# Modulated LayerNorm attention block with output projection and low-rank experts

A Trainium2 kernel in raw Bass, and a series of changes to it. Each change is traced through the code, then its result is given.

The kernel runs in three stages, `project`, `attend` and `finish`, each with its own SBUF and PSUM tensors, semaphores and one block of five engine streams. `project` normalises and modulates `x` in halves of 256 rows, splits activations and weights into a high and a low part, and writes Q, K and V to DRAM. `attend` takes 16 steps per batch and head group: the tensor engine forms transposed scores with the row maximum as three extra rows, the scalar engine writes exponentials into the slots of `p_t`, and the vector engine divides numerator by denominator. `finish` passes each 128-row tile through the output projection, a second LayerNorm and routed low-rank experts, with the engines working at different lags. Within a block, semaphore counts order the transfers between engines and the reuse of slots.

## The inputs

The reference program's inputs, by name, type and shape:

~~~text
L0_attn_x: float32 [4, 1024, 1024]
L0_attn_wq_w: float32 [1024, 1024]
L0_attn_wq_b: float32 [1024]
L0_attn_wk_w: float32 [1024, 256]
L0_attn_wk_b: float32 [256]
L0_attn_wv_w: float32 [1024, 256]
L0_attn_wv_b: float32 [256]
L0_attn_wo_w: float32 [1024, 1024]
L0_attn_wo_b: float32 [1024]
L0_ffn_router_w: float32 [4, 1024]
L0_ffn_A: float32 [4, 16, 1024]
L0_ffn_B: float32 [4, 1024, 16]
L0_c: float32 [4, 1024]
L0_wmod: float32 [1024, 6144]
~~~

## The kernel

This version passes the check below. Parts that the changes do not touch are left out, as marked.

~~~python
from contextlib import ExitStack
import concourse.bass as bass
from concourse import mybir
ALU = mybir.AluOpType
ACT = mybir.ActivationFunctionType
F32 = mybir.dt.float32
F32R = mybir.dt.float32r
BF16 = mybir.dt.bfloat16
AX_X = mybir.AxisListType.X
P = 128
EPS = 1e-5
GATE_FLOOR = 0.25
def is_int(i, value):
    return isinstance(i, int) and i == value
def adaln_block(nc, x, w_q, w_k, w_v, w_o, b_q, b_k, b_v, b_o, lora_in, lora_out, c_t, w_mod, ident_in, earlier_in, out):
    NTOK, D = x.shape
    NB = c_t.shape[2]
    S = NTOK // NB
    KT = D // P
    NKV = w_k.shape[1]
    HD = 32
    REP = D // NKV
    G = NKV // HD
    E = 4
    R = lora_out.shape[0] // E
    BLK = 512
    NBLK = NTOK // BLK
    KVT = NKV // P
    assert S == 2 * BLK and REP * HD == P and KT == 8 and NBLK == 8 and G == 8
    NIT = NB * G
    q_hi_d = nc.dram_tensor("q_hi_d", (NIT, P, S), F32, kind="Internal").ap()
    q_lo_d = nc.dram_tensor("q_lo_d", (NIT, P, S), F32, kind="Internal").ap()
    k_hi_d = nc.dram_tensor("k_hi_d", (NIT * HD, S), F32, kind="Internal").ap()
    k_lo_d = nc.dram_tensor("k_lo_d", (NIT * HD, S), F32, kind="Internal").ap()
    v_d = nc.dram_tensor("v_d", (NIT, P, S // P, HD), F32, kind="Internal").ap()
    att_d = nc.dram_tensor("att_d", (NIT, P, S), F32, kind="Internal").ap()
    mod_raw_d = nc.dram_tensor("mod_raw_d", (4, NB, D), F32, kind="Internal").ap()
    mod_gate_d = nc.dram_tensor("mod_gate_d", (4, NB, D), F32, kind="Internal").ap()
    with ExitStack() as whole:
        def keep(name, shape, dt):
            return whole.enter_context(nc.sbuf_tensor(name, shape, dt))
# ... lines 42 to 48 left out
def project(nc, x, w_q, w_k, w_v, b_q, b_k, b_v, c_t, w_mod, ident_in, ident,
            q_hi_d, q_lo_d, k_hi_d, k_lo_d, v_d, mod_raw_d, mod_gate_d):
    NTOK, D = x.shape
    NB = c_t.shape[2]
    KT = D // P
    NKV = w_k.shape[1]
    KVT = NKV // P
    HD = 32
    G = NKV // HD
    NW = D + 2 * NKV
    BLK = 512
    HALF = 256
    HT = HALF // P
    QG, KG, VG = KT, KVT, BLK // P
    NG = QG + KG + VG
    QK = QG + KG
    SLOTS = 4
    MOD_CHUNKS = 2 * KT
    W_CHUNKS = 2 * KT
    OBANKS = 4
    NBLK = NTOK // BLK
    PREPARE = {-1: [("fetch", 0)], 0: [("stats", 0)], 1: [("norm", 0)], 2: [("turn", 0, 0), ("turn", 0, 1)],
# ... lines 71 to 74 left out
    MODULATE = {-1: [("rows", 0)], 3: [("mod", 0), ("rows", 1)], 11: [("mod", 1)]}
    FIRST = [ev for hf in range(2) for ev in
# ... lines 77 to 93 left out
    with ExitStack() as ctx:
        def sb(name, shape, dt):
            return ctx.enter_context(nc.sbuf_tensor(name, shape, dt))
        def sem(name):
            return ctx.enter_context(nc.semaphore(name))
# ... lines 99 to 126 left out
        t_ps = ctx.enter_context(nc.psum_tensor("t_ps", [P, 2, 512], F32))
        o_ps = ctx.enter_context(nc.psum_tensor("o_ps", [P, OBANKS, 512], F32))
        m_ps = ctx.enter_context(nc.psum_tensor("m_ps", [P, 512], F32))
# ... lines 130 to 140 left out
        xn_ready = sem("xn_ready")
        waited = sem("waited")
        ln_step = sem("ln_step")
        turned = sem("turned")
# ... lines 145 to 158 left out
        with nc.Block() as block:
            @block.sync
            def _(sp):
                def fetch(half):
                    sp.wait_ge(turned, half * KT)
                    sp.dma_start(xn[:, :, :], x[bass.ds(half * HALF, HALF), :].rearrange("(t p) d -> p t d", p=P))\
                      .then_inc(x_in, 16)
# ... lines 166 to 169 left out
                sp.dma_start(bias_v[:, :], b_v.partition_broadcast(P)).then_inc(small_in, 16)
                fetch(0)
                for ch in range(MOD_CHUNKS):
                    if ch >= SLOTS:
                        sp.wait_ge(stage_used, ch - SLOTS + 1)
                    sp.dma_start(stage[:, ch % SLOTS, :].rearrange("p (k n) -> p k n", k=KT),
                                 w_mod_t[:, :, ch * P:(ch + 1) * P]).then_inc(stage_in[ch % SLOTS], 16)
                for ch in range(W_CHUNKS):
                    slot = ch % SLOTS
                    if ch < SLOTS:
                        sp.wait_ge(stage_used, MOD_CHUNKS - SLOTS + ch + 1)
                    else:
                        if ch == SLOTS:
                            fetch(1)
                        sp.wait_ge(w_lo_done, ch - SLOTS + 1)
                    rows = slice((ch // 2) * P, (ch // 2 + 1) * P)
                    if ch % 2 == 0:
                        sp.dma_start(stage[:, slot, :], w_q[rows, :]).then_inc(stage_in[slot], 16)
                    else:
                        sp.dma_start(stage[:, slot, 0:NKV], w_k[rows, :]).then_inc(stage_in[slot], 16)
                        sp.dma_start(stage[:, slot, NKV:2 * NKV], w_v[rows, :]).then_inc(stage_in[slot], 16)
                sp.wait_ge(w_lo_done, W_CHUNKS)
                def do(i, b, par, evs, vec):
                    cols = slice(par * BLK, (par + 1) * BLK)
                    for ev in evs:
                        if ev[0] == "fetch":
                            fetch(i * 2 + (2 + ev[1]))
                        elif ev[0] == "group" and ev[1] < QK:
                            g = ev[1]
                            if g < QG:
                                dst_hi = q_hi_d.rearrange("i p s -> (i p) s")
                                dst_lo = q_lo_d.rearrange("i p s -> (i p) s")
                                rows = bass.ds(b * (G * P) + g * P, P)
                            else:
# ... lines 204 to 215 left out
                        elif ev[0] == "rows":
                            sp.wait_ge(stage_used, vec * (2 * SLOTS) + (MOD_CHUNKS + ev[1] * SLOTS))
                            for s in range(SLOTS):
                                sp.dma_start(stage[:, s, :],
                                             w_mod_t[:, ev[1] * SLOTS + s, bass.ds(vec * D + 2 * D, D)])\
                                  .then_inc(stage_in[s], 16)
                        elif ev == ("mod", 1):
# ... lines 223 to 235 left out
            def _(act):
                act.wait_ge(small_in, 80)
                nc.scalar.activation(ce[:, :, :], cs[:, :, :], ACT.Exp, scale=-1.0).then_inc(c_exp, 1)
                count = [0] * SLOTS
                def weights():
                    for ch in range(W_CHUNKS):
                        slot, kt = ch % SLOTS, ch // 2
                        count[slot] += 16 if ch % 2 == 0 else 32
                        act.wait_ge(stage_in[slot], 16 * MOD_CHUNKS // SLOTS + count[slot])
                        cols = slice(0, D) if ch % 2 == 0 else slice(D, NW)
                        nc.scalar.copy(w_hi[:, kt, cols], stage[:, slot, 0:cols.stop - cols.start])\
                          .then_inc(w_hi_done, 1)
                def do(i, b, par, evs, vec):
                    for ev in evs:
                        if ev[0] == "stats":
                            half = i * 2 + (2 + ev[1])
                            act.wait_ge(stats_done, half + 1)
                            nc.scalar.activation(std[:, :], mv[:, :, 1], ACT.Sqrt, bias=eps[:, 0:1])\
                              .then_inc(std_done, 1)
                        elif ev[0] == "turn":
                            hf, kt = ev[1:]
                            tile = i * (2 * KT) + ((2 + hf) * KT + kt)
                            if kt == 0 and hf == 0 and not is_int(i, -1):
                                act.wait_ge(o_ready, i * NG)
                            act.wait_ge(h_ready, tile + 1)
                            nc.scalar.copy(h_hi[:, 1 - par, kt, hf * HALF:(hf + 1) * HALF], h_f[:, kt % 2, :])\
                              .then_inc(h_hi_done, 1)
                        elif ev[0] == "group" and ev[1] < QK:
                            g = ev[1]
                            act.wait_ge(o_taken, i * NG + (g + 1))
                            act.wait_ge(qk_out[g % 2], i * (32 * QK // 2) + 32 * (g // 2))
                            nc.scalar.copy(o_hi[:, g % 2, :], o_f[:, g % 2, :]).then_inc(o_hi_done, 1)
                do(-1, -1, 1, FIRST, None)
                weights()
                blocks(act, do)
            @block.gpsimd
            def _(pool):
                def weights():
                    for ch in range(W_CHUNKS):
                        slot, kt = ch % SLOTS, ch // 2
                        cols = slice(0, D) if ch % 2 == 0 else slice(D, NW)
                        pool.wait_ge(w_hi_done, ch + 1)
                        nc.gpsimd.tensor_tensor(w_lo[:, kt, cols], stage[:, slot, 0:cols.stop - cols.start],
                                                w_hi[:, kt, cols].bitcast(F32), ALU.subtract).then_inc(w_lo_done, 1)
                def do(i, b, par, evs, vec):
                    for ev in evs:
                        if ev[0] == "turn":
                            hf, kt = ev[1:]
                            tile = i * (2 * KT) + ((2 + hf) * KT + kt)
                            cols = slice(hf * HALF, (hf + 1) * HALF)
                            pool.wait_ge(h_hi_done, tile + 1)
                            nc.gpsimd.tensor_tensor(h_lo[:, 1 - par, kt, cols], h_f[:, kt % 2, :],
                                                    h_hi[:, 1 - par, kt, cols].bitcast(F32), ALU.subtract)\
                              .then_inc(h_lo_done, 1)
                        elif ev[0] == "group" and ev[1] < QK:
                            g = ev[1]
                            pool.wait_ge(o_hi_done, i * QK + (g + 1))
                            nc.gpsimd.tensor_tensor(o_lo[:, g % 2, :], o_f[:, g % 2, :],
                                                    o_hi[:, g % 2, :].bitcast(F32), ALU.subtract)\
                              .then_inc(o_lo_done, 1)
                do(-1, -1, 1, FIRST, None)
                weights()
                blocks(pool, do)
            @block.vector
            def _(dve):
# ... lines 301 to 310 left out
                def do(i, b, par, evs, vec):
                    for ev in evs:
                        if ev[0] == "stats":
# ... lines 314 to 319 left out
                            dve.wait_ge(ln_step, half * 2 + 1)
                            dve.sem_inc(waited, 1)
                            for t in range(HT):
                                last = nc.vector.bn_aggr(mv[:, t, :], stats[:, t, :, :].rearrange("p c s -> p (c s)"))
# ... lines 324 to 364 left out
                        elif ev == ("mod", 1):
                            dve.wait_ge(stage_used, vec * (2 * SLOTS) + (MOD_CHUNKS + 2 * SLOTS))
                            dve.wait_ge(row_out, vec * (16 * 8))
                            nc.vector.tensor_copy(mrow[:, :], m_ps[:, 0:HALF]).then_inc(row_step, 1)
# ... lines 369 to 381 left out
            def _(pe):
                pe.wait_ge(c_done, 1)
                for ch in range(MOD_CHUNKS):
                    pe.wait_ge(stage_in[ch % SLOTS], 16 * (ch // SLOTS + 1))
                    w = stage[:, ch % SLOTS, :].rearrange("p (k n) -> p k n", k=KT)
                    for kt in range(KT):
# ... lines 388 to 390 left out
                def do(i, b, par, evs, vec):
                    for ev in evs:
# ... lines 393 to 422 left out
                        elif ev[0] == "mod":
                            part = ev[1]
                            if part == 0 and not (is_int(vec, 0)):
                                pe.wait_ge(row_ready, vec)
                            for s in range(SLOTS):
                                pe.wait_ge(stage_in[s], vec * 32 + (stage_base[s] + 16 * (part + 1)))
                                for j in range(4):
                                    last = nc.tensor.matmul(m_ps[32 * j:32 * j + 32, 0:HALF],
                                                            c_rep[:, part * SLOTS + s, :],
                                                            stage[:, s, j * HALF:(j + 1) * HALF],
                                                            start=(part == 0 and s == 0),
                                                            stop=(part == 1 and s == SLOTS - 1))
                                last.then_inc(stage_used, 1)
                stage_base = [16 * MOD_CHUNKS // SLOTS + sum(16 if ch % 2 == 0 else 32 for ch in range(W_CHUNKS)
                                                             if ch % SLOTS == s) for s in range(SLOTS)]
                do(-1, -1, 1, FIRST, None)
                pe.wait_ge(w_lo_done, W_CHUNKS)
                blocks(pe, do)
def attend(nc, w_o, ident, wo_hi, wo_lo, q_hi_d, q_lo_d, k_hi_d, k_lo_d, v_d, att_d):
    NIT, _, S = q_hi_d.shape
    HD = 32
    REP = P // HD
    KT = w_o.shape[0] // P
    D = w_o.shape[1]
    SCALE = float(HD) ** -0.5
    QW = 512
    NQW = S // QW
    NKT = S // P
    STEPS = NQW * NKT
    TILES = STEPS * REP
    STACK = 3 * HD
    ROWS = STACK + 3
    PT = 4
    LATE = 3
    ring = []
    for j in range(REP):
        for t in range(NKT):
            if j and t == LATE:
                ring.append(("m", j - 1))
            ring.append(("s", j, t))
    ring.append(("m", REP - 1))
    NRING = len(ring)
    PLAN = {s: [] for s in range(STEPS)}
    per_step = [3, 3, 3, 3, 3, 4, 3, 3, 3, 3, 4]
    at = 0
# ... lines 468 to 472 left out
    with ExitStack() as ctx:
        def sb(name, shape, dt):
            return ctx.enter_context(nc.sbuf_tensor(name, shape, dt))
        def ps(name, shape):
            return ctx.enter_context(nc.psum_tensor(name, shape, F32))
        def sem(name):
            return ctx.enter_context(nc.semaphore(name))
        q_st = sb("q_st", [ROWS, 2, REP, S], F32R)
        k_st = sb("k_st", [ROWS, 2, S], F32R)
        v_sb = sb("v_sb", [P, 2, NKT, HD], F32)
        p_t = sb("p_t", [P, PT, REP, QW], F32)
        ones = sb("ones", [P, HD], F32)
        ident_b = sb("ident_b", [P, P], BF16)
        mx = sb("mx", [P, 2, NKT], F32)
        rest1 = sb("rest1", [P, NKT], F32)
        rest2 = sb("rest2", [P, NKT], F32)
        m_parts = sb("m_parts", [P, 2, NKT, P], BF16)
        num_sb = sb("num_sb", [P, QW], F32)
        den_sb = sb("den_sb", [P, QW], F32)
# ... lines 492 to 526 left out
        def s_count(r):
            return sum(e[0] == "s" for e in ring[:r])
        def m_count(r):
            return sum(e[0] == "m" for e in ring[:r])
        NS, NM = s_count(NRING), m_count(NRING)
        with nc.Block() as block:
            @block.sync
            def _(sp):
                def load_qk(it, u):
                    for row, src in ((0, q_hi_d), (1, q_lo_d), (2, q_hi_d)):
                        sp.dma_start(q_st[row * HD:(row + 1) * HD, u, :, :].bitcast(F32),
                                     src.rearrange("i (j d) s -> (i j) d s", d=HD)[bass.ds(it * REP, REP)]
                                     .rearrange("j d s -> d j s")).then_inc(qk_in[u], 16)
                    for row, src in ((0, k_hi_d), (1, k_hi_d), (2, k_lo_d)):
                        sp.dma_start(k_st[row * HD:(row + 1) * HD, u, :].bitcast(F32), src[bass.ds(it * HD, HD), :])\
                          .then_inc(qk_in[u], 16)
                def load_v(it, u):
                    sp.dma_start(v_sb[:, u, :, :], v_d.rearrange("i p t c -> (i p) t c")[bass.ds(it * P, P)])\
                      .then_inc(v_in[u], 16)
                def store(half, par, it):
                    sp.wait_ge(a_ready, half + 1)
                    sp.dma_start(att_d.rearrange("i p s -> (i p) s")[bass.ds(it * P, P), par * QW:(par + 1) * QW],
                                 a_sb[:, par, :]).then_inc(a_out[par], 16)
                load_qk(0, 0)
                load_v(0, 0)
                load_qk(1, 1)
                def do(it, u, first, more):
                    if not first:
                        store(it * 2 - 1, 1, it - 1)
                    if more:
                        if not first:
                            sp.wait_ge(pv_done, it * STEPS)
                        load_v(it + 1, 1 - u)
                    store(it * 2, 0, it)
                    if more and not is_int(it, NIT - 2):
                        sp.wait_ge(st_ready, it * TILES + TILES)
                        load_qk(it + 2, u)
                iterations(sp, do)
                store(2 * NIT - 1, 1, NIT - 1)
                for u in range(2):
                    sp.wait_ge(a_out[u], 16 * NIT)
            @block.gpsimd
            def _(pool):
                nc.gpsimd.memset(ones[:, :], 1.0)
                nc.gpsimd.memset(m_parts[:, :, :, :], 0.0)
                nc.gpsimd.tensor_copy(ident_b[:, :], ident[:, :]).then_inc(consts, 1)
                def split(n):
                    for u in range(2):
                        if not is_int(n, 0):
                            pool.wait_ge(wo_lo_done, n * 2)
                        pool.dma_start(wo_st[:, u, :], w_o[bass.ds(n * (2 * P) + u * P, P), :]).then_inc(wo_in[u], 16)
                    for u in range(2):
                        pool.wait_ge(wo_in[u], n * 16 + 16)
                        hi = wo_hi[:, bass.ds(n * 2 + u, 1), :].rearrange("p k n -> p (k n)")
                        lo = wo_lo[:, bass.ds(n * 2 + u, 1), :].rearrange("p k n -> p (k n)")
                        nc.gpsimd.tensor_copy(hi, wo_st[:, u, :]).then_inc(wo_hi_done, 1)
                        pool.wait_ge(wo_hi_done, n * 2 + (u + 1))
                        nc.gpsimd.tensor_tensor(lo, wo_st[:, u, :], hi.bitcast(F32), ALU.subtract)\
                          .then_inc(wo_lo_done, 1)
                split(0)
                with pool.Fori(1, KT // 2) as n:
                    split(n)
            @block.scalar
            def _(act):
                def put(it, u, r):
                    j = ring[r][1]
                    if j == 0 and not is_int(it, 0) and not is_int(it, 1):
                        act.wait_ge(st_ready, it * TILES - TILES)
                    act.wait_ge(m_ready, it * NM + (j + 1))
                    nc.scalar.copy(q_st[STACK:ROWS, u, j, :], s_ps[STACK:ROWS, r % 2, :]).then_inc(m_put, 1)
                for r in range(NRING):
                    if ring[r][0] == "m":
                        put(0, 0, r)
                def take_num(half):
                    act.wait_ge(pv_done, half * NKT + NKT)
                    if not is_int(half, 0):
                        act.wait_ge(a_ready, half)
                    nc.scalar.copy(num_sb[:, :], num_ps[:, :]).then_inc(num_taken, 1)
                def do(it, u, first, more):
                    for s in range(STEPS):
                        if s % NKT == 1 and not (first and s == 1):
                            take_num(it * 2 + (s // NKT - 1))
                        if not (first and s < PT):
                            act.wait_ge(pv_done, it * STEPS + (s - PT + 1))
                        for j in range(REP):
                            tile = it * TILES + (s * REP + j)
                            act.wait_ge(st_ready, tile + 1)
                            nc.scalar.activation(p_t[:, s % PT, j, :], st_ps[:, j % 2, :], ACT.Exp, scale=SCALE)\
                              .then_inc(exp_done, 1)
                        if more:
                            for r in PLAN[s]:
                                if ring[r][0] == "m":
                                    put(it + 1, 1 - u, r)
                iterations(act, do)
                take_num(2 * NIT - 1)
            @block.vector
            def _(dve):
                nc.vector.memset(k_st[STACK:ROWS, :, :].bitcast(F32), 1.0).then_inc(consts, 1)
                dve.wait_ge(consts, 2)
                def entry(it, u, r):
                    if ring[r][0] != "s":
                        return
                    j, t = ring[r][1:]
                    dve.wait_ge(s_ready, it * NS + (j * NKT + t + 1))
                    nc.vector.tensor_reduce(mx[:, j % 2, t:t + 1], s_ps[:, r % 2, :], AX_X, ALU.max)\
                      .then_inc(max_done, 1)
                    if t < NKT - 1:
                        return
                    dve.wait_ge(max_done, it * NS + (j * NKT + t + 1))
                    if not (is_int(it, 0) and j < 2):
                        dve.wait_ge(m_ready, it * NM + (j - 1))
                    part = [m_parts[:, j % 2, :, STACK + n] for n in range(3)]
                    base = it * (4 * REP) + 4 * j
                    nc.vector.tensor_scalar(part[0], mx[:, j % 2, :], -1.0, None, ALU.mult).then_inc(m_step, 1)
                    dve.wait_ge(m_step, base + 1)
                    nc.vector.scalar_tensor_tensor(rest1[:, :], mx[:, j % 2, :], -1.0, part[0], ALU.mult,
                                                   ALU.subtract).then_inc(m_step, 1)
                    dve.wait_ge(m_step, base + 2)
                    nc.vector.tensor_copy(part[1], rest1[:, :]).then_inc(m_step, 1)
                    dve.wait_ge(m_step, base + 3)
                    nc.vector.tensor_tensor(rest2[:, :], rest1[:, :], part[1], ALU.subtract).then_inc(m_step, 1)
                    dve.wait_ge(m_step, base + 4)
                    nc.vector.tensor_copy(part[2], rest2[:, :]).then_inc(m_made, 1)
                for r in range(NRING):
                    entry(0, 0, r)
                def divide(half, par):
                    dve.wait_ge(pv_done, half * NKT + NKT)
                    nc.vector.tensor_copy(den_sb[:, :], den_ps[:, :]).then_inc(den_taken, 1)
                    dve.wait_ge(den_taken, half + 1)
                    nc.vector.reciprocal(rden[:, :], den_sb[:, :]).then_inc(rden_done, 1)
                    dve.wait_ge(rden_done, half + 1)
                    dve.wait_ge(num_taken, half + 1)
                    if not (is_int(half, 0) or is_int(half, 1)):
                        dve.wait_ge(a_out[par], (half - par) * 8)
                    nc.vector.tensor_tensor(a_sb[:, par, :], num_sb[:, :], rden[:, :], ALU.mult).then_inc(a_ready, 1)
                def do(it, u, first, more):
                    for s in range(STEPS):
                        if s % NKT == 1 and not (first and s == 1):
                            divide(it * 2 + (s // NKT - 1), (s // NKT - 1) % 2)
                        if more:
                            for r in PLAN[s]:
                                entry(it + 1, 1 - u, r)
                iterations(dve, do)
                divide(2 * NIT - 1, 1)
            @block.tensor
            def _(pe):
                pe.wait_ge(consts, 2)
                def entry(it, u, r):
                    if r >= 2:
                        before = r - 2
                        kind, s_n, m_n = ring[before][0], s_count(before) + 1, m_count(before) + 1
                        if kind == "s":
                            pe.wait_ge(max_done, it * NS + s_n)
                        else:
                            pe.wait_ge(m_put, it * NM + m_n)
                    elif not is_int(it, 0):
                        if r == 0:
                            pe.wait_ge(max_done, it * NS)
                        else:
                            pe.wait_ge(m_put, it * NM)
                    if ring[r][0] == "s":
                        j, t = ring[r][1:]
                        if r == 0:
                            pe.wait_ge(qk_in[u], (it - u) * 48 + 96)
                        for n in range(NQW):
                            last = nc.tensor.matmul(s_ps[:, r % 2, n * QW:(n + 1) * QW],
                                                    q_st[0:STACK, u, j, t * P:(t + 1) * P],
                                                    k_st[0:STACK, u, n * QW:(n + 1) * QW], start=True, stop=True)
                        last.then_inc(s_ready, 1)
                    else:
                        j = ring[r][1]
                        pe.wait_ge(m_made, it * NM + (j + 1))
                        for t in range(NKT):
                            last = nc.tensor.matmul(s_ps[:, r % 2, t * P:(t + 1) * P], m_parts[:, j % 2, t, :],
                                                    ident_b[:, :], start=True, stop=True)
                        last.then_inc(m_ready, 1)
                for r in range(NRING):
                    entry(0, 0, r)
                def scores(it, u, s, j):
                    tile = it * TILES + (s * REP + j)
                    if not (is_int(it, 0) and s == 0 and j < 2):
                        pe.wait_ge(exp_done, tile - 1)
                    if s == 0:
                        pe.wait_ge(m_put, it * NM + (j + 1))
                    half, kt = s // NKT, s % NKT
                    nc.tensor.matmul(st_ps[:, j % 2, :], k_st[:, u, kt * P:(kt + 1) * P],
                                     q_st[:, u, j, half * QW:(half + 1) * QW], start=True, stop=True)\
                      .then_inc(st_ready, 1)
# ... lines 715 to 732 left out
                def do(it, u, first, more):
                    for s in range(STEPS):
                        plan = PLAN[s] if more else []
                        prev = (it, u, s - 1) if s else (it - 1, 1 - u, STEPS - 1)
                        scores(it, u, s, 0)
                        scores(it, u, s, 1)
                        if plan:
                            entry(it + 1, 1 - u, plan[0])
                        if not (first and s == 0):
                            add(*prev, "num")
                        if len(plan) > 3:
                            entry(it + 1, 1 - u, plan[3 - 2])
                        scores(it, u, s, 2)
                        scores(it, u, s, 3)
                        for r in plan[2 if len(plan) > 3 else 1:][:1]:
                            entry(it + 1, 1 - u, r)
                        if not (first and s == 0):
                            add(*prev, "den")
                        for r in plan[3 if len(plan) > 3 else 2:]:
                            entry(it + 1, 1 - u, r)
# ... lines 753 to 755 left out
def finish(nc, x, b_o, lora_in, lora_out, earlier_in, ident, wo_hi, wo_lo, att_d, mod_raw_d, mod_gate_d, out):
    NTOK, D = x.shape
    KT = D // P
    NB = mod_raw_d.shape[1]
    G = att_d.shape[0] // NB
    E = 4
    ER = lora_out.shape[0]
    R = ER // E
    LORA_SCALE = 4.0
    NT = NTOK // P
    TPB = NT // NB
    HW = 512
    XR = 8
    with ExitStack() as ctx:
        def sb(name, shape, dt):
            return ctx.enter_context(nc.sbuf_tensor(name, shape, dt))
        def ps(name, shape):
            return ctx.enter_context(nc.psum_tensor(name, shape, F32))
        def sem(name):
            return ctx.enter_context(nc.semaphore(name))
# ... lines 776 to 814 left out
        MID_T = slice(P, 2 * P)
# ... lines 816 to 828 left out
        xn_ready = sem("xn2_ready")
        waited = sem("waited2")
        waited_pe = sem("waited_pe")
        turned = sem("turned2")
        h_ready = sem("h2_ready")
# ... lines 834 to 843 left out
        TABLES = 16 * (6 + 2 * NB)
# ... lines 845 to 852 left out
        LAG = 4
# ... lines 854 to 857 left out
        def batch(table, b):
            return table[:, bass.ds(b, 1), :].rearrange("p b n -> p (b n)")
        with nc.Block() as block:
# ... lines 861 to 873 left out
                def do(slot, b, t):
                    now = tile_of(slot, b, t, 0)
                    if now:
                        T, b, t = now
                        u = t % 2
                        if not (is_int(T, 0) or is_int(T, 1)):
                            sp.wait_ge(a_lo_done, T - 1)
                        src = att_d.rearrange("i p s -> (i p) s")[bass.ds(b * (G * P), G * P), t * P:(t + 1) * P]
                        sp.dma_start(a_f[:, u, :, :], src.rearrange("(k p) s -> p k s", p=P)).then_inc(a_in[u], 16)
                        if not (isinstance(T, int) and T < 4):
                            sp.wait_ge(x1_ready, T - 3)
                        sp.dma_start(x_sb[:, t % 4, :], x[bass.ds(T * P, P), :]).then_inc(x_in[t % 4], 16)
# ... lines 886 to 895 left out
            @block.gpsimd
            def _(pool):
                def do(slot, b, t):
                    now = tile_of(slot, b, t, 0)
                    if now:
                        T, b, t = now
                        u = t % 2
                        pool.wait_ge(a_hi_done, T + 1)
                        nc.gpsimd.tensor_tensor(a_lo[:, u, :, :], a_f[:, u, :, :], a_hi[:, u, :, :].bitcast(F32),
                                                ALU.subtract).then_inc(a_lo_done, 1)
                slots(pool, do)
            @block.scalar
            def _(act):
                def do(slot, b, t):
                    now = tile_of(slot, b, t, 0)
                    if now:
                        T, _, tt = now
                        u = tt % 2
                        act.wait_ge(a_in[u], (T - u) * 8 + 16)
                        if not (is_int(T, 0) or is_int(T, 1)):
                            act.wait_ge(o_ready, T * 2 - 2)
                        nc.scalar.copy(a_hi[:, u, :, :], a_f[:, u, :, :]).then_inc(a_hi_done, 1)
                    now = tile_of(slot, b, t, 2)
                    if now:
                        act.wait_ge(var_done, now[0] + 1)
                        nc.scalar.activation(std[:, :], mv[:, 1:2], ACT.Sqrt, bias=eps[:, 0:1]).then_inc(std_done, 1)
                    now = tile_of(slot, b, t, 3)
                    if now:
                        act.wait_ge(low_ready, now[0] + 1)
                        nc.scalar.activation(ex[:, :], low[:, :], ACT.Exp).then_inc(ex_done, 1)
                    now = tile_of(slot, b, t, 2)
                    if now:
                        T, bb, tt = now
                        act.wait_ge(prep, 3)
                        act.wait_ge(turned, T + 1)
                        for kt in range(KT):
                            last = nc.scalar.activation(h_t[:, tt % 2, kt, :], t_ps[:, kt * P:(kt + 1) * P],
                                                        ACT.Identity, bias=batch(shift2, bb)[:, kt:kt + 1],
                                                        scale=batch(scale2, bb)[:, kt:kt + 1])
                        last.then_inc(h_ready, 1)
                    now = tile_of(slot, b, t, 3)
                    if now:
                        T, _, tt = now
                        act.wait_ge(gmid_turned, T + 1)
                        nc.scalar.copy(gmid_t[:, tt % 2, :], g_ps[0:ER, MID_T]).then_inc(gmid_taken, 1)
                act.wait_ge(consts, 1)
                act.wait_ge(prep, 3)
                slots(act, do)
            @block.vector
            def _(dve):
                nc.vector.memset(eps[:, :], EPS)
                nc.vector.memset(ones[:, :].bitcast(F32), 1.0)
                nc.vector.memset(bo[:, :].bitcast(F32), 0.0).then_inc(consts, 1)
                dve.wait_ge(consts, 1)
                dve.wait_ge(tables_in, TABLES)
                nc.vector.tensor_copy(bo[0:1, :], bo_f[:, :])
# ... lines 952 to 955 left out
                nc.vector.tensor_scalar(scale2[:, :, :].rearrange("p b k -> p (b k)"), t_ps[:, P:P + NB * KT],
                                        1.0, None, ALU.add).then_inc(prep, 1)
                dve.wait_ge(prep, 1)
                nc.vector.tensor_tensor(bo[32:33, :], bo_f[:, :], bo[0:1, :].bitcast(F32), ALU.subtract)\
                  .then_inc(prep, 2)
                def do(slot, b, t):
                    now = tile_of(slot, b, t, 2)
                    if now:
                        T, bb, tt = now
                        xs = x1[:, tt % XR, :]
                        if not (isinstance(T, int) and T < XR):
                            dve.wait_ge(y_out[tt % XR], (T - tt) * (16 // XR))
                        dve.wait_ge(o_ready, T * 2 + 2)
                        nc.vector.tensor_tensor(xs, o_ps[:, tt % 2, :], batch(ga, bb), ALU.mult).then_inc(ln_step, 1)
                        dve.wait_ge(ln_step, T * 3 + 1)
                        dve.wait_ge(x_in[tt % 4], (T - tt % 4) * 4 + 16)
                        nc.vector.tensor_tensor(xs, xs, x_sb[:, tt % 4, :], ALU.add).then_inc(x1_ready, 1)
                        dve.wait_ge(x1_ready, T + 1)
                        for c in range(2):
                            last = nc.vector.bn_stats(stats[:, c, :], xs[:, c * HW:(c + 1) * HW])
                        last.then_inc(ln_step, 1)
                        dve.wait_ge(ln_step, T * 3 + 2)
                        dve.sem_inc(waited, 1)
                        nc.vector.bn_aggr(mv[:, :], stats[:, :, :].rearrange("p c s -> p (c s)")).then_inc(var_done, 1)
                        dve.wait_ge(std_done, T + 1)
                        nc.vector.reciprocal(rstd[:, :], std[:, :]).then_inc(ln_step, 1)
                        dve.wait_ge(ln_step, T * 3 + 3)
                        if not is_int(T, 0):
                            dve.wait_ge(turned, T)
                        nc.vector.tensor_scalar(xn[:, :], xs, mv[:, 0:1], rstd[:, :], ALU.subtract, ALU.mult)\
                          .then_inc(xn_ready, 1)
                    mids = tile_of(slot, b, t, 3)
                    if mids:
                        T = mids[0]
                        at = [0]
# ... lines 991 to 994 left out
                        STEPS = 9
# ... lines 996 to 1010 left out
                    if mids:
# ... lines 1012 to 1016 left out
                        assert at[0] == STEPS
                        if not is_int(T, 0):
                            dve.wait_ge(gmid_turned, T)
                        nc.vector.tensor_tensor(gmid[:, :].rearrange("p (e r) -> p e r", e=E),
# ... lines 1021 to 1033 left out
            def _(pe):
# ... lines 1035 to 1038 left out
                last.then_inc(mod_turned, 1)
                pe.wait_ge(prep, 3)
                def project_half(now, half):
                    T, _, tt = now
                    cols = slice(half * HW, (half + 1) * HW)
                    u = tt % 2
                    if half == 0:
                        pe.wait_ge(a_lo_done, T + 1)
                        if not (is_int(T, 0) or is_int(T, 1)):
                            pe.wait_ge(x1_ready, T - 1)
                    for k in range(KT):
                        for n, (a, w) in enumerate(((a_hi, wo_hi), (a_hi, wo_lo), (a_lo, wo_hi))):
                            nc.tensor.matmul(o_ps[:, u, cols], a[:, u, k, :], w[:, k, cols],
                                             start=(k == 0 and n == 0), stop=False)
                    nc.tensor.matmul(o_ps[:, u, cols], ones[:, :], bo[:, cols], start=False, stop=True)\
                      .then_inc(o_ready, 1)
                def experts_half(now, half):
                    T, bb, tt = now
                    if half == 0:
                        pe.wait_ge(gmid_taken, T + 1)
                    if not (is_int(T, 0) and half == 0):
                        pe.wait_ge(y_ready, T * 2 + half)
                    pe.sem_inc(waited_pe, 1)
                    nc.tensor.matmul(d_ps[:, :], gmid_t[:, tt % 2, :], batch(up, bb)[:, half * HW:(half + 1) * HW],
                                     start=True, stop=True).then_inc(d_ready, 1)
                def do(slot, b, t):
                    proj, turn, mids, add = (tile_of(slot, b, t, lag) for lag in (1, 2, 3, 4))
                    if proj:
                        project_half(proj, 0)
                    if mids:
                        T, _, tt = mids
                        pe.wait_ge(h_ready, T + 1)
                        if not is_int(T, 0):
                            pe.wait_ge(gmid_taken, T)
                        for k in range(KT):
                            last = nc.tensor.matmul(g_ps[:, 0:P], h_t[:, tt % 2, k, :], down[:, k, :],
                                                    start=k == 0, stop=k == KT - 1)
                        last.then_inc(mid_ready, 1)
                    if add:
                        experts_half(add, 0)
                    if proj:
                        project_half(proj, 1)
                    if turn:
                        T = turn[0]
                        pe.wait_ge(xn_ready, T + 1)
                        if not is_int(T, 0):
                            pe.wait_ge(h_ready, T)
                        for k in range(KT):
                            last = nc.tensor.transpose(t_ps[:, k * P:(k + 1) * P], xn[:, k * P:(k + 1) * P], ident[:, :])
                        last.then_inc(turned, 1)
                    if mids:
                        T = mids[0]
                        pe.wait_ge(prep, 3)
                        pe.wait_ge(gmid_ready, T + 1)
                        nc.tensor.transpose(g_ps[0:ER, MID_T], gmid[:, :], ident[:, :]).then_inc(gmid_turned, 1)
                    if add:
                        experts_half(add, 1)
                slots(pe, do)
def kernel(L0_attn_x, L0_attn_wq_w, L0_attn_wq_b, L0_attn_wk_w, L0_attn_wk_b, L0_attn_wv_w, L0_attn_wv_b,
           L0_attn_wo_w, L0_attn_wo_b, L0_ffn_router_w, L0_ffn_A, L0_ffn_B, L0_c, L0_wmod):
    import numpy as np
    import concourse.bacc as bacc
    from concourse.bass_utils import run_bass_kernel_spmd
    def tiles(a):
        return np.ascontiguousarray(a.reshape(-1, P, a.shape[-1]).transpose(1, 0, 2))
# ... lines 1104 to 1126 left out
    args = {n: nc.dram_tensor(n, a.shape, mybir.dt.from_np(a.dtype), kind="ExternalInput").ap()
            for n, a in arrays.items()}
    out = nc.dram_tensor("out", (bsz * s, d), F32, kind="ExternalOutput").ap()
# ... lines 1130 to 1133 left out
~~~

## The check

Each version is built for the chip and then run in the instruction-level simulator with its race detector on. The run must end, and the outputs must be finite and agree with the reference within bounds. A version can fail by a data race (a PSUM bank conflict among them), a semaphore race, a deadlock, NaN or inf, wrong values, a read of memory that it has not written, or a refusal by the build. The simulator fills memory that was never written with NaN and refuses most reads of bytes that still belong to an earlier tile.

## Change 1, to the kernel above

~~~diff
--- before.py
+++ after.py
@@ -570,10 +570,9 @@
                 nc.gpsimd.memset(ones[:, :], 1.0)
                 nc.gpsimd.memset(m_parts[:, :, :, :], 0.0)
                 nc.gpsimd.tensor_copy(ident_b[:, :], ident[:, :]).then_inc(consts, 1)
-                def split(n):
+                with pool.Fori(0, KT // 2) as n:
                     for u in range(2):
-                        if not is_int(n, 0):
-                            pool.wait_ge(wo_lo_done, n * 2)
+                        pool.wait_ge(wo_lo_done, n * 2)
                         pool.dma_start(wo_st[:, u, :], w_o[bass.ds(n * (2 * P) + u * P, P), :]).then_inc(wo_in[u], 16)
                     for u in range(2):
                         pool.wait_ge(wo_in[u], n * 16 + 16)
@@ -583,9 +582,6 @@
                         pool.wait_ge(wo_hi_done, n * 2 + (u + 1))
                         nc.gpsimd.tensor_tensor(lo, wo_st[:, u, :], hi.bitcast(F32), ALU.subtract)\
                           .then_inc(wo_lo_done, 1)
-                split(0)
-                with pool.Fori(1, KT // 2) as n:
-                    split(n)
             @block.scalar
             def _(act):
                 def put(it, u, r):
@@ -1054,11 +1050,11 @@
                       .then_inc(o_ready, 1)
                 def experts_half(now, half):
                     T, bb, tt = now
+                    pe.wait_ge(prep, 3)
                     if half == 0:
                         pe.wait_ge(gmid_taken, T + 1)
                     if not (is_int(T, 0) and half == 0):
                         pe.wait_ge(y_ready, T * 2 + half)
-                    pe.sem_inc(waited_pe, 1)
                     nc.tensor.matmul(d_ps[:, :], gmid_t[:, tt % 2, :], batch(up, bb)[:, half * HW:(half + 1) * HW],
                                      start=True, stop=True).then_inc(d_ready, 1)
                 def do(slot, b, t):
~~~

The change folds `split(0)` and the following loop into one `pool.Fori(0, KT // 2)` with an unconditional `wo_lo_done` wait, and replaces the `waited_pe` increment in `experts_half` with a wait on `prep`. Two things are to be checked: whether the `wo_lo_done` wait passes at `n` of 0 and still protects `wo_st` afterwards, and whether the `d_ps` matmul stays behind `gmid_taken` and `y_ready`.

`pool.Fori(0, KT // 2)` makes four trips, `n` from 0 to 3, and each trip loads slots `u` 0 and 1 of `wo_st`. At `n` of 0 the wait asks for `wo_lo_done` at 0, which a count starting at 0 meets. At `n` of 1, 2 and 3 it asks for 2, 4 and 6. Each trip adds two, one per `tensor_tensor`, and that subtraction is issued only after `pool.wait_ge(wo_hi_done, n * 2 + (u + 1))`, so the `tensor_copy` reading the same slot has completed too. A slot is reloaded only after both of its readers. `wo_in[u]` gains 16 per trip against waits of 16, 32, 48 and 64.

`experts_half` is called only from `do`, which `slots(pe, do)` runs after `pe.wait_ge(prep, 3)`; the new wait repeats a count already reached. The waits for `gmid_taken` at `T + 1` and `y_ready` at `T * 2 + half` still stand in the tensor engine's stream ahead of the matmul. No printed line waits on `waited_pe`, and its increment touched no tensor, so `d_ps` is written no earlier.

Verdict: it passes the check.

Result: the version passed the check.

## Change 2, on top of change 1

~~~diff
--- before.py
+++ after.py
@@ -179,8 +179,6 @@
                     if ch < SLOTS:
                         sp.wait_ge(stage_used, MOD_CHUNKS - SLOTS + ch + 1)
                     else:
-                        if ch == SLOTS:
-                            fetch(1)
                         sp.wait_ge(w_lo_done, ch - SLOTS + 1)
                     rows = slice((ch // 2) * P, (ch // 2 + 1) * P)
                     if ch % 2 == 0:
@@ -188,6 +186,7 @@
                     else:
                         sp.dma_start(stage[:, slot, 0:NKV], w_k[rows, :]).then_inc(stage_in[slot], 16)
                         sp.dma_start(stage[:, slot, NKV:2 * NKV], w_v[rows, :]).then_inc(stage_in[slot], 16)
+                fetch(1)
                 sp.wait_ge(w_lo_done, W_CHUNKS)
                 def do(i, b, par, evs, vec):
                     cols = slice(par * BLK, (par + 1) * BLK)
@@ -568,6 +567,7 @@
             @block.gpsimd
             def _(pool):
                 nc.gpsimd.memset(ones[:, :], 1.0)
+                nc.gpsimd.memset(k_st[STACK:ROWS, :, :].bitcast(F32), 1.0)
                 nc.gpsimd.memset(m_parts[:, :, :, :], 0.0)
                 nc.gpsimd.tensor_copy(ident_b[:, :], ident[:, :]).then_inc(consts, 1)
                 with pool.Fori(0, KT // 2) as n:
@@ -617,8 +617,7 @@
                 take_num(2 * NIT - 1)
             @block.vector
             def _(dve):
-                nc.vector.memset(k_st[STACK:ROWS, :, :].bitcast(F32), 1.0).then_inc(consts, 1)
-                dve.wait_ge(consts, 2)
+                dve.wait_ge(consts, 1)
                 def entry(it, u, r):
                     if ring[r][0] != "s":
                         return
@@ -666,7 +665,7 @@
                 divide(2 * NIT - 1, 1)
             @block.tensor
             def _(pe):
-                pe.wait_ge(consts, 2)
+                pe.wait_ge(consts, 1)
                 def entry(it, u, r):
                     if r >= 2:
                         before = r - 2
@@ -1050,11 +1049,11 @@
                       .then_inc(o_ready, 1)
                 def experts_half(now, half):
                     T, bb, tt = now
-                    pe.wait_ge(prep, 3)
                     if half == 0:
                         pe.wait_ge(gmid_taken, T + 1)
                     if not (is_int(T, 0) and half == 0):
                         pe.wait_ge(y_ready, T * 2 + half)
+                    pe.sem_inc(waited_pe, 1)
                     nc.tensor.matmul(d_ps[:, :], gmid_t[:, tt % 2, :], batch(up, bb)[:, half * HW:(half + 1) * HW],
                                      start=True, stop=True).then_inc(d_ready, 1)
                 def do(slot, b, t):
~~~

The change moves `fetch(1)` behind the weight loads, moves the `k_st` memset to GpSimd, lowers the `consts` waits to 1 and restores the `waited_pe` increment for the `prep` wait. Two things are to be checked: whether every `w_lo_done` wait ahead of `fetch(1)` can be met without the second half of `x`, and whether `consts` at 1 covers `k_st` rows `STACK:ROWS`.

On the sync queue the weight loop fills `stage` for `ch` 0 to 3 and stops at `sp.wait_ge(w_lo_done, ch - SLOTS + 1)`, which at `ch` 4 asks for 1. `w_lo_done` is incremented only in GpSimd's `weights()`, which follows `do(-1, -1, 1, FIRST, None)`, and `FIRST` spans `for hf in range(2)`. With `i` of -1, `tile` is `hf * 8 + kt`, so GpSimd's first turn of `hf` 1 waits for `h_hi_done` at 9. The scalar engine gives that increment after `act.wait_ge(h_ready, tile + 1)`, also 9, for a tile made from the second half of `x`. Only `fetch(1)` loads that half, and it stands behind the loop. Sync waits for GpSimd, GpSimd for scalar, scalar for that half, and the half for sync.

`consts` has one increment left, on the `tensor_copy` to `ident_b`. By the Trainium skill's page "GPSIMD Engine Reference", each core works through its shares in order and completion needs all eight cores, so 1 covers the `k_st` memset. But `project` never ends: `w_lo_done` stays at 0.

Verdict: it deadlocks.

Result: the version deadlocked.

~~~text
DeadlockException: Deadlock detected!
simulate(): machine quiescent with 33 timeline(s) still parked — deadlock:
  core 0 I-1213: parked on SemWait { wait: SyncWait { sync_type: semaphore, id: 119, ant_name: Some("h_hi_done"), wait_mode: sem_ge_imm, wait_value: Some(9), wait_reg: None }, receive_overhead_ns: 35 }
  core 0 I-1215: parked on DeviceAcquire { device: Engine { engine: Pool, component: WAIT_STAGE }, role: OTHER, parts: DeviceParts { mask: 65535, mode: 0 } }
  core 0 I-1217: parked on DeviceAcquire { device: Engine { engine: Pool, component: WAIT_STAGE }, role: OTHER, parts: DeviceParts { mask: 65535, mode: 0 } }
  core 0 I-1219: parked on DeviceAcquire { device: Engine { engine: Pool, component: WAIT_STAGE }, role: OTHER, parts: DeviceParts { mask: 65535, mode: 0 } }
[cut]
~~~

## Change 3, to the kernel above

~~~diff
--- before.py
+++ after.py
@@ -452,7 +452,11 @@
     TILES = STEPS * REP
     STACK = 3 * HD
     ROWS = STACK + 3
-    PT = 4
+    PT = NKT
+    SUMMED = 6
+    SUMS = SUMMED - 1
+    LATE_DEN = 3
+    DIVIDE = 4
     LATE = 3
     ring = []
     for j in range(REP):
~~~

The change raises `PT` from 4 to `NKT`, which doubles the slots of `p_t`, and adds four constants to `attend`. Two things are to be checked: whether the larger `p_t` fits in SBUF beside the other tensors live in `attend`, and whether the `pv_done` wait at distance `PT` lets the scalar engine rewrite a `p_t` slot only after its last matmul read.

`S` is 1024, so `NKT` and `PT` are 8. One partition of `p_t` holds 8 × 4 × 512 fp32 values, 64 KiB instead of 32. Beside it lie `q_st` with 32 KiB, `k_st` 8, `v_sb` 2, `m_parts` 4, `num_sb` and `den_sb` 2 each, and, as their indexing shows, `rden` 2, `a_sb` 4, `wo_st` 8, `wo_hi` and `wo_lo` 32 each. With 1 KiB of small tensors that is 193 KiB. The Trainium skill's page "SBUF — State Buffer" gives about 208 KiB usable.

Let g be `it * STEPS + s`. `STEPS` is 16, a multiple of 8, so step g writes slot g % 8, last used at step g - 8. The scalar engine waits for `pv_done` at g - 7. `divide` takes a half's eight steps as summed at `half * NKT + NKT`, one count per step, so g - 7 covers step g - 8. The steps exempted by `first and s < PT` fill slots 0 to 7 for the first time. The wait only asks for less than it did, so it closes no circle, and apart from `SUMS = SUMMED - 1` no printed line reads the four constants.

Verdict: it passes the check.

Result: the version passed the check.
